# A change to a kernel

A Trainium2 kernel in raw Bass. Each change is traced through the code before it is run; then its result is given, and at the end why.

## The inputs

From the reference program:

~~~python
kernel_name = 'mk_xattn_seq_d2_seqx_r4_78b9ad'
~~~

The reference program's inputs, by name, type and shape:

~~~text
x: float32 [16, 128, 512]
ctx_2048: float32 [16, 128, 512]
L0_xattn_ln1_w: float32 [512]
L0_xattn_ln1_b: float32 [512]
L0_xattn_ln2_w: float32 [512]
L0_xattn_ln2_b: float32 [512]
L0_xattn_maa_x: float32 [512]
L0_xattn_maa_w1: float32 [512, 160]
L0_xattn_maa_w2: float32 [5, 32, 512]
L0_xattn_maa_stack: float32 [5, 512]
L0_xattn_time_decay: float32 [512]
L0_xattn_decay_w1: float32 [512, 64]
L0_xattn_decay_w2: float32 [64, 512]
L0_xattn_faaaa: float32 [32, 16]
L0_xattn_Wr: float32 [512, 512]
L0_xattn_Wk: float32 [512, 512]
L0_xattn_Wv: float32 [512, 512]
L0_xattn_Wg: float32 [512, 512]
L0_xattn_Wo: float32 [512, 512]
L0_xattn_gn_w: float32 [512]
L0_xattn_gn_b: float32 [512]
L0_xattn_ffn_maa_k: float32 [512]
L0_xattn_ffn_maa_r: float32 [512]
L0_xattn_ffn_Wk: float32 [512, 512]
L0_xattn_ffn_Wr: float32 [512, 512]
L0_xattn_ffn_Wv: float32 [512, 512]
L1_xattn_ln1_scale: float32 [512]
L1_xattn_ln1_offset: float32 [512]
L1_xattn_wq1: float32 [512, 2048]
L1_xattn_bq1: float32 [2048]
L1_xattn_wk1: float32 [512, 2048]
L1_xattn_bk1: float32 [2048]
L1_xattn_wv1: float32 [512, 2048]
L1_xattn_bv1: float32 [2048]
L1_xattn_wo1: float32 [2048, 512]
L1_xattn_bo1: float32 [512]
L1_xattn_bias_k1: float32 [1, 1, 16, 128]
L1_xattn_bias_v1: float32 [1, 1, 16, 128]
L1_xattn_ln2_scale: float32 [512]
L1_xattn_ln2_offset: float32 [512]
L1_xattn_wq2: float32 [512, 2048]
L1_xattn_bq2: float32 [2048]
L1_xattn_wk2: float32 [512, 2048]
L1_xattn_bk2: float32 [2048]
L1_xattn_wv2: float32 [512, 2048]
L1_xattn_bv2: float32 [2048]
L1_xattn_wo2: float32 [2048, 512]
L1_xattn_bo2: float32 [512]
L1_xattn_bias_k2: float32 [1, 1, 16, 128]
L1_xattn_bias_v2: float32 [1, 1, 16, 128]
L1_xattn_ln_mlp_scale: float32 [512]
L1_xattn_ln_mlp_offset: float32 [512]
L1_xattn_w_fc1: float32 [512, 2048]
L1_xattn_b_fc1: float32 [2048]
L1_xattn_w_fc2: float32 [2048, 512]
L1_xattn_b_fc2: float32 [512]
~~~

## The kernel

This version passes the check below. Parts that the changes do not touch are left out, as marked.

~~~python
import math
from contextlib import ExitStack
import numpy as np
import concourse.bass as bass
from concourse import mybir
ALU = mybir.AluOpType
ACT = mybir.ActivationFunctionType
AX = mybir.AxisListType.X
F32 = mybir.dt.float32
FR = mybir.dt.float32r
P = 128
B, L, E = 16, 128, 512
EC = E // P
NQ = B // 4
QT = 4 * L
# ... lines 16 to 24 left out
VEC = {n: i * EC for i, n in enumerate(VEC_NAMES)}
# ... lines 26 to 33 left out
def mm3(pe, out, lhs, rhs, first, last):
    pe.matmul(out, lhs[0], rhs[0], start=first, stop=False)
    pe.matmul(out, lhs[0], rhs[1], start=False, stop=False)
    return pe.matmul(out, lhs[1], rhs[0], start=False, stop=last)
# ... lines 38 to 45 left out
def layernorm_dve(v, x4, xn4, stats, mv, std, rstd, bn_done, stats_ready, std_ready, xn0_ready, n, link):
# ... lines 47 to 49 left out
    for b in range(4):
        v.tensor_scalar(xn4[:, b, :], x4[:, b, :], mv[:, b, 0:1], rstd[:, b:b + 1], ALU.subtract,
                        ALU.mult).then_inc(xn0_ready, 1)
def time_mix(nc, io, x2, common):
    MIX = [None, 1, 2, 0, 3, 4]
    STEPS = 32
    with ExitStack() as ctx:
# ... lines 57 to 67 left out
        vec, ident, eps, xq, xres, raw = [common[n] for n in ("vec", "ident", "eps", "xq", "xres", "raw")]
# ... lines 69 to 82 left out
        lora2p = sb("lora2p", [96, 5, E], FR)
# ... lines 84 to 100 left out
        h5 = sb("h5", [P, QT])
# ... lines 102 to 104 left out
        rr, packed = shared("rr", [P, EC, QT], "packed", [96, 4, QT])
        kk, h5_split = shared("kk", [P, EC, 4, L + 1], "h5_split", [P, 4, QT])
# ... lines 107 to 112 left out
        first_in, const_in = sem("first_in"), sem("const_in")
        wv_in, wkr_in, spread_in, late_in = sem("wv_in"), sem("wkr_in"), sem("spread_in"), sem("late_in")
        w_hi_ready, w_ready = sem("w_hi_ready"), sem("w_ready")
# ... lines 116 to 122 left out
        lora_full, lora_out, hl_hi, hl_lo = sem("lora_full"), sem("lora_out"), sem("hl_hi"), sem("hl_lo")
        pack_in = [sem("pack_in%d" % s) for s in range(3)]
# ... lines 125 to 134 left out
        y_ready, wo_full = sem("y_ready"), sem("wo_full")
        def flat(tile):
            return tile[:, :, :, :].rearrange("p a b c -> p (a b c)")[:, 0:4 * QT].rearrange("p (a b) -> p a b", a=4)
        def place(j, c):
            return (j - 1) * 4 + c if j < 3 else 16 + c if j == 4 else 8 + 2 * c + (j == 5)
        def quad3(ap):
            return ap.rearrange("p (b t) -> p b t", b=4)
        state = [flat(xn)[:, 0:2, :], flat(xn)[:, 2:4, :]]
        prod = [xf[:, 0:2, :], xf[:, 2:4, :], sx[:, 0:2, :], sx[:, 2:4, :]]
        h4 = ew[0:LORA, :]
        xnT = [vb[:, c, :] for c in range(EC)]
        gn = [pj[0], pj[0], pj[0], mx[1]]
        head_sum = grs
        raw_lora2 = wd[:].rearrange("p c b t -> p c (b t)")[0:96, :, :]
        raw_lora2_last = flat(vv)[0:96, 2:3, :]
        FIRST = (("vec", vec), ("ident", ident), ("prev1", prev), ("lora1", lora1), ("dec1", dec1))
        N_FIRST = 16 * len(FIRST)
# ... lines 152 to 157 stand in the diff
            def load_x(q, b):
                sp.dma_start(xq[:, b, :], io["x"][bass.ds(q * 4 + b, 1)].rearrange("a t e -> (a t) e")).then_inc(x_in[b // 3], 16)
            for b in range(4):
                load_x(0, b)
            for name, tile in FIRST:
                sp.dma_start(tile[:], io[name]).then_inc(first_in, 16)
            sp.dma_start(wv[:], io["l0w"][0]).then_inc(wv_in, 16)
            sp.dma_start(raw_lora2, io["lora2r"][:, 0:4, :]).then_inc(spread_in, 16)
            sp.dma_start(raw_lora2_last, io["lora2r"][:, 4:5, :]).then_inc(spread_in, 16)
            for name, tile in CONSTS:
                sp.dma_start(tile[:], io[name]).then_inc(const_in, 16)
            def store(q):
                sp.wait_ge(res_added, q * 4 + 4)
                sp.dma_start(x2[bass.ds(q * 4, 4)].rearrange("b t e -> t b e"), xres[:]).then_inc(x2_out, 16)
            def load_rows(q):
                sp.wait_ge(xn0_ready, q * 4)
                for b in range(4):
                    load_x(q, b)
            def load_states(q):
                if q > 0:
# ... lines 178 to 186 stand in the diff
                sp.wait_ge(x2_out, q * 16 + 16)
                sp.dma_start(xres[:], io["x"][bass.ds(q * 4, 4)].rearrange("b t e -> t b e")).then_inc(res_in, 16)
                if q < NQ - 2:
                    load_rows(q + 2)
                if q < NQ - 1:
                    load_states(q + 1)
                    store(q)
            sp.wait_ge(xn0_ready, NQ * 4)
            sp.dma_start(xq[:], x2[0:4].rearrange("b t e -> t b e")).then_inc(x_in[0], 16)
            sp.dma_start(common["prev0"][:], io["prev0"]).then_inc(cm_first_in, 16)
            for w, (full, count) in enumerate(((v_full, NQ * 4), (k_full, NQ * 4), (r_full, NQ * 4))):
                sp.wait_ge(full, count)
                sp.dma_start((wv, wk, wr)[w], io["l0w"][5 + w]).then_inc(cm_first_in, 16)
            store(NQ - 1)
        @block.gpsimd
        def _(gp):
            gp.memset(eps[:], EPS).then_inc(ready, 1)
            gp.memset(rest[:], 0.0).then_inc(x2_out, 16)
            def pack(s, m):
                hi, lo = (h5_split[32 * m:32 * m + 32, 0, :], h5_split[32 * m:32 * m + 32, 1, :]) if m < 4 else (
                    h5_split[0:LORA, 2, :], h5_split[0:LORA, 3, :])
                for k, part in enumerate((hi, hi, lo)):
                    gp.dma_start(packed[32 * k:32 * k + 32, s % 4, :], part).then_inc(pack_in[min(s, 2)], 16)
            def receptance_key(q, f):
# ... lines 211 to 218 left out
                gp.tensor_tensor(quad3(h5[:]), quad3(rr[:, f, :]), kk[:, f, :, 1:L + 1], ALU.mult).then_inc(rk_ready, 1)
            def value_lo(q, c):
                gp.wait_ge(v_hi_ready, q * 3 + c)
                gp.tensor_tensor(quad3(v_lo[:, c % 2, :]), vv[:, c, :, 0:L], quad3(v_hi[:, c % 2, :]), ALU.subtract).then_inc(v_split_ready, 1)
            def bonus(q, f):
                gp.wait_ge(bonus_out, q * 4 + (f + 1))
                if f < 2 and q > 0:
                    gp.wait_ge(cent_full, q * 4)
                gp.tensor_tensor(quad3(bb[:, f % 2, :]), quad3(ew[:]), vv[:, f, :, 1:L + 1], ALU.mult).then_inc(bonus_used, 1)
            def gate_mix(q, c):
                gp.wait_ge(xg_mixed, q * 4 + (c + 1))
                gp.tensor_tensor(xg[:, c, :], xg[:, c, :], sx[:, c, :], ALU.mult).then_inc(xg_ready, 1)
                gp.wait_ge(xg_ready, q * 8 + (2 * c + 1))
                gp.tensor_tensor(quad3(xg[:, c, :]), quad3(xg[:, c, :]), xn[:, c, :, 1:L + 1], ALU.add).then_inc(xg_ready, 1)
            def add_bonus(q, f):
                gp.wait_ge(att_ready, q * 4 + (f + 1))
                gp.wait_ge(bonus_used, q * 8 + (f * 2 + 2 if f < 3 else 6))
                gp.tensor_tensor(h5[:], h5[:], bb[:, f % 2, :], ALU.add).then_inc(bonus_used, 1)
            gp.wait_ge(w_ready, 1)
            gp.memset(wd[:], 0.0).then_inc(ready, 1)
# ... lines 239 to 246 stand in the diff
                pack(4, MIX[5])
                if q == 0:
# ... lines 249 to 255 stand in the diff
                gp.wait_ge(xf_ready, q * 20 + 20)
                receptance_key(q, 0)
                for t in range(STEPS):
                    if t >= 4:
                        gp.wait_ge(rs_used, q * STEPS + (t - 3))
                    gp.wait_ge(scanned, q * (3 * STEPS) + 3 * (t + 1))
                    g = t // 8
                    gp.tensor_tensor(prod[t % 4], state[t % 2], rr[:, g:g + 1, :].broadcast_to([P, 2, QT]), ALU.mult).then_inc(rs_ready, 1)
                    for f in reversed(range(EC)):
                        if t == 8 * f - 1:
                            receptance_key(q, f)
                        if t == 8 * f + 2:
                            bonus(q, f)
                        if t == 8 * f + 10:
                            add_bonus(q, f)
                        if f > 0 and t == 8 * f - 4:
# ... lines 272 to 274 left out
        def _(act):
            def roots(q):
                act.wait_ge(stats_ready, q + 1)
                act.activation(std[:, :], mv[:, :, 1], ACT.Sqrt, bias=eps[:]).then_inc(std_ready, 1)
# ... lines 279 to 284 left out
                act.wait_ge(xnT_full, q * 4 + (c + 1))
                act.activation(xn[:, c, :, 1:L + 1], quad3(xnT[c]), ACT.Identity,
                               bias=vec[:, VEC["ln1_b"] + c:VEC["ln1_b"] + c + 1],
                               scale=vec[:, VEC["ln1_w"] + c:VEC["ln1_w"] + c + 1]).then_inc(xn_ready, 1)
            def attended(q, f):
                act.wait_ge(rs_used, q * STEPS + 8 * (f + 1))
                if f < 3:
                    act.wait_ge(bonus_full, q * 4 + (f + 2))
                act.activation(h5[:], mx[f % 2][:], ACT.Copy).then_inc(att_ready, 1)
            def square(q, f):
                act.wait_ge(cent_full, q * 4 + (f + 1))
                if f < 3:
                    act.wait_ge(bonus_used, q * 8 + (2 * f + 2))
                act.activation(ew[:], mx[f % 2][:], ACT.Square).then_inc(cent_out, 1)
                w = VEC["gn_w"] + f
                act.activation(vv[:, f, :, 1:L + 1], quad3(mx[f % 2][:]), ACT.Identity, scale=vec[:, w:w + 1]).then_inc(cent_out, 1)
            def deviation(q, f):
# ... lines 302 to 307 stand in the diff
                act.activation(h5_split[:, 0, :], h5[:], ACT.Copy).then_inc(hl_hi, 1)
                act.wait_ge(lora_full, q * 3 + 2)
# ... lines 310 to 319 stand in the diff
            def body(q, first, last=False):
                def decay(f):
                    act.wait_ge(decay_full, q * 4 + (f + 1))
                    if first and f == 0:
                        act.wait_ge(ready, 2)
                    if f > 0:
                        act.wait_ge(decay_out, q * 8 + 2 * f)
                    else:
                        act.wait_ge(hl_lo, q * 2 + 2)
                    col = VEC["time_decay"] + f
                    act.activation(ew[:], pj[(1 + f) % 2][:], ACT.Exp, bias=vec[:, col:col + 1]).then_inc(decay_out, 1)
                    act.wait_ge(decay_out, q * 8 + (2 * f + 1))
                    act.activation(wd[:, f, :, 1:L], quad3(ew[:])[:, :, 0:L - 1], ACT.Exp, scale=-1.0).then_inc(decay_out, 1)
                def value(f):
                    act.wait_ge(v_full, q * 4 + (f + 1))
                    if first and f == 0:
                        act.wait_ge(pad_ready, 1)
                    act.activation(vv[:, f, :, 1:L + 1], quad3(pj[1][:]), ACT.Copy).then_inc(v_free, 1)
                def receptance(f):
                    act.wait_ge(r_full, q * 4 + (f + 1))
                    if f == 0:
                        act.wait_ge(mx_full, q * 20 + 20)
                    act.activation(rr[:, f, :], pj[1][:], ACT.Copy).then_inc(r_free, 1)
                def key(f):
# ... lines 344 to 350 stand in the diff
                    act.activation(quad3(v_hi[:, c % 2, :]), vv[:, c, :, 0:L], ACT.Copy).then_inc(v_hi_ready, 1)
                def bonus(f):
                    act.wait_ge(bonus_full, q * 4 + (f + 1))
                    act.activation(ew[:], pj[0][:], ACT.Copy).then_inc(bonus_out, 1)
                def gate(f):
                    act.wait_ge(g_full, q * 4 + (f + 1))
                    act.activation(gg[:, f, :], pj[1][:], ACT.Silu).then_inc(g_ready, 1)
                def gate_mix(c):
                    act.wait_ge(mx_full, q * 20 + (place(5, c) + 1))
                    if c == 0 and not first:
                        act.wait_ge(g_full, q * 4)
                    s = VEC["stack%d" % MIX[5]] + c
                    act.activation(xg[:, c, :], mx[1][:], ACT.Identity, bias=vec[:, s:s + 1]).then_inc(xg_mixed, 1)
                decay(0)
                decay(1)
                gate_mix(0)
                gate_mix(1)
# ... lines 368 to 372 left out
                if first:
                    act.wait_ge(const_in, N_CONST)
                    act.activation(spread_r[:], spread_v[:], ACT.Copy).then_inc(w_hi_ready, 1)
                key(0)
                act.wait_ge(s0_in, q * 16 + 16)
                for t in range(STEPS):
                    act.wait_ge(vb_full, q * STEPS + (t + 1))
                    d = 2 * (t % 8)
                    act.activation(vb[:, 2 * (t % 2):2 * (t % 2) + 2, 0:QT:L], s0[:, t // 8, d:d + 2, :], ACT.Copy).then_inc(s0_set, 1)
                    if t == 1:
                        receptance(0)
                    for f in range(EC):
# ... lines 385 to 400 left out
                            deviation(q, f)
                        if not last and t == (20, 22, 24, 28)[f]:
                            norm_apply(q + 1, f)
                    if not last and t == 15:
                        roots(q + 1)
            def joint(q):
                for c in range(EC):
                    if c < 2:
                        act.wait_ge(rs_ready, q * STEPS + (STEPS - 1 + c))
                    normalised(q + 1, c)
                attended(q, 3)
                square(q, 3)
                deviation(q, 3)
                front(q + 1, False)
            def closing(q):
                attended(q, 3)
                roots(NQ)
# ... lines 418 to 423 stand in the diff
            act.wait_ge(first_in, N_FIRST)
            for c in range(EC):
                normalised(0, c)
            front(0, True)
            body(0, True)
            joint(0)
            with act.Fori(1, NQ - 1) as q:
                body(q, False)
                joint(q)
            body(NQ - 1, False, True)
            closing(NQ - 1)
        @block.vector
        def _(v):
            def norm_stats(q, b):
                if b == 0:
                    v.wait_ge(x_in[0], q * 48 + 48)
                elif b == 3:
# ... lines 441 to 455 left out
            def shift(q):
# ... lines 457 to 460 left out
                for c in range(EC):
                    v.wait_ge(xn_ready, q * 4 + (c + 1))
                    v.tensor_tensor(quad3(sx[:, c, :]), xn[:, c, :, 0:L], xn[:, c, :, 1:L + 1], ALU.subtract).then_inc(sx_ready, 1)
# ... lines 464 to 467 left out
            def mix(q, j, c, first=False):
                s = VEC["stack%d" % MIX[j]] + c
                n, own = place(j, c), (j - 1) * 4 + c + 1
                if j > 1 and c == 0 and not first:
# ... lines 472 to 478 left out
            def mixes(q, j, first=False):
                for c in range(EC):
                    mix(q, j, c, first)
            def hidden_lo(q):
                v.wait_ge(hl_hi, q * 2 + 1)
                v.tensor_tensor(h5_split[:, 1, :], h5[:], h5_split[:, 0, :], ALU.subtract).then_inc(hl_lo, 1)
            def hidden_lo_last(q):
                v.wait_ge(hl_hi, q * 2 + 2)
                v.tensor_tensor(h5_split[0:LORA, 3, :], h4, h5_split[0:LORA, 2, :], ALU.subtract).then_inc(hl_lo, 1)
# ... lines 488 to 504 left out
            def body(q, first, last=False):
                for c in range(EC):
                    mix(q, 4, c, first)
                    if first:
                        norm_stats(q + 1, c)
                if first:
# ... lines 511 to 514 left out
                for t in range(STEPS):
# ... lines 516 to 521 left out
                    v.tensor_tensor(pair4, pair4, kk[:, g:g + 1, :, 0:L].broadcast_to([P, 2, 4, L]), ALU.mult).then_inc(scanned, 1)
# ... lines 523 to 533 left out
                    if not last and t == 17:
                        norm_scale(q + 1)
                    if not last and t == 18:
# ... lines 537 to 561 left out
            def next_rows():
# ... lines 563 to 568 left out
                for b in range(4):
                    v.tensor_scalar(xq[:, b, :], xq[:, b, :], mv[:, b, 0:1], rstd[:, b:b + 1], ALU.subtract,
                                    ALU.mult).then_inc(cm_first_in, 1)
            def closing(q):
                gated(q, 2)
                next_rows()
                inverse(q, 3)
                gated(q, 3)
                residual(q)
            v.memset(std[:], 1.0)
            for b in range(4):
                norm_stats(0, b)
            norm_gather(0)
            norm_scale(0)
            norm_shift(0)
            v.wait_ge(first_in, N_FIRST)
            shift(0)
            v.wait_ge(const_in, N_CONST)
# ... lines 587 to 597 stand in the diff
            body(0, True)
            joint(0)
            for q in range(1, NQ - 1):
                body(q, False)
                joint(q)
            body(NQ - 1, False, True)
            closing(NQ - 1)
        @block.tensor
        def _(pe):
            def mix(q, j, c):
                n = place(j, c)
                if j == 5 and c > 0 or j == 4 and c == 1:
                    pe.wait_ge(xg_mixed, q * 4 + (c if j == 5 else 4))
# ... lines 611 to 617 stand in the diff
                for b in range(4):
                    ins = pe.transpose(xnT[c][:, b * P:(b + 1) * P], xa[:, b, c * P:(c + 1) * P], ident[:])
                ins.then_inc(xnT_full, 1)
            def lora(q, k, c):
                pe.wait_ge(xf_ready, q * 20 + (c + 1))
                rows = (P, LORA)[k]
                ins = pe.matmul(pj[1 - k][0:rows, :], lora1[:, c, k * P:k * P + rows], xf[:, c, :], start=c == 0, stop=c == EC - 1)
                if c == EC - 1:
                    ins.then_inc(lora_full, 1)
            def decay_in(q, c):
                if c == 0:
                    pe.wait_ge(lora_out, q * 3 + 1)
                pe.wait_ge(xf_ready, q * 20 + (4 + c + 1))
                ins = pe.matmul(pj[1][:], dec1[:, c, :], xf[:, c, :], start=c == 0, stop=c == EC - 1)
                if c == EC - 1:
                    ins.then_inc(lora_full, 1)
            def accumulate(q, t):
# ... lines 635 to 643 left out
            def centred(q, f):
                pe.wait_ge(bonus_used, q * 8 + (2 * f + 3 if f < 3 else 8))
                pe.matmul(mx[f % 2][:], centre[:], h5[:], start=True, stop=True).then_inc(cent_full, 1)
# ... lines 647 to 665 left out
            def decays(q, f):
# ... lines 667 to 670 left out
                for k in range(2):
                    pe.matmul(pj[(1 + k) % 2][:], dec2[64 * k:64 * k + 64, (f + k) * P:(f + k + 1) * P], h5[64 * k:64 * k + 64, :],
                              start=True, stop=True).then_inc(decay_full, 1)
            def body(q, first):
                def bonus(f):
                    pe.wait_ge(rk_ready, q * 4 + (f + 1))
                    if f == 0:
                        pe.wait_ge(decay_out, q * 8 + 8)
                        if first:
                            pe.wait_ge(w_ready, 1)
# ... lines 681 to 684 left out
                    pe.matmul(pj[0][:], head_sum_u[:, f, :], h5[:], start=True, stop=True).then_inc(bonus_full, 1)
                def spread(t):
# ... lines 687 to 689 left out
                    if t == 0:
                        pe.wait_ge(v_free, q * 4 + 1)
                        if not first:
                            pe.wait_ge(res_added, q * 4)
                    elif t > 0 and t % 8 == 0:
                        pe.wait_ge(v_split_ready, q * 3 + g)
                        if first and g == 1:
                            pe.wait_ge(w_hi_ready, 3)
# ... lines 698 to 701 left out
                            k = 32 * (2 * (t % 2) + e)
                            ins = pe.matmul(vb[:, 2 * (t % 2) + e, :], spread_v[k:k + 32, u, :], vv[k:k + 32, 0, :, 0:L], start=True, stop=True)
                    else:
                        for part in (v_hi, v_lo):
                            for e in range(2):
                                k = 32 * (2 * (t % 2) + e)
                                ins = pe.matmul(vb[:, 2 * (t % 2) + e, :], spread_r[k:k + 32, u, :], part[k:k + 32, g % 2, :],
                                                start=part is v_hi, stop=part is v_lo)
                    ins.then_inc(vb_full, 1)
                def project(w, x, f, chunks, full):
                    for c in chunks:
                        ins = pe.matmul(pj[1][:], w[:, c, f * P:(f + 1) * P], x[:, c, :], start=c == 0, stop=c == EC - 1)
                    if EC - 1 in chunks:
                        ins.then_inc(full, 1)
                def value(f, chunks):
                    if 0 in chunks:
                        if f == 0:
# ... lines 719 to 725 stand in the diff
                            pe.wait_ge(g_ready, q * 4 + (f - 1))
                    project(wv, xv, f, chunks, v_full)
                def key(f, chunks):
                    if 0 in chunks:
                        pe.wait_ge(v_free, q * 4 + (f + 1))
                        if f == 0:
                            pe.wait_ge(xf_ready, q * 20 + 16)
                            if first:
                                pe.wait_ge(wkr_in, 32)
                    project(wk, xk, f, chunks, k_full)
                def receptance(f, chunks):
                    if 0 in chunks:
                        pe.wait_ge(k_free, q * 4 + (f + 1))
                        if f == 0:
                            pe.wait_ge(xf_ready, q * 20 + 20)
                    project(wr, xr, f, chunks, r_full)
                def gate(f, chunks):
                    if 0 in chunks:
# ... lines 744 to 749 left out
                        if first and f == 0:
# ... lines 751 to 791 left out
            def joint(q):
# ... lines 793 to 804 left out
                lora(n, 0, 0)
                centred(q, 3)
                lora(n, 0, 1)
                variance(q, 3)
                lora(n, 0, 2)
                first_output(q, 2)
                lora(n, 0, 3)
                unpacks(q, 3)
                pe.wait_ge(y_ready, q * 8 + 6)
                lora(n, 1, 0)
                lora(n, 1, 1)
                first_output(q, 3)
                lora(n, 1, 2)
                lora(n, 1, 3)
# ... lines 819 to 835 left out
                mix(n, 2, 3)
                output(q, 2, 0)
                output(q, 2, 1)
                decays(n, 0)
                mix(n, 3, 0)
                mix(n, 5, 0)
                output(q, 2, 2)
                output(q, 2, 3)
                mix(n, 3, 1)
                mix(n, 5, 1)
                output(q, 3, 0)
                decays(n, 2)
                output(q, 3, 1)
                mix(n, 3, 2)
                mix(n, 5, 2)
                output(q, 3, 2)
                output(q, 3, 3)
# ... lines 853 to 861 stand in the diff
                mix(0, 1, 1)
                mix(0, 1, 2)
                decay_in(0, 0)
                mix(0, 1, 3)
                decay_in(0, 1)
                mix(0, 2, 0)
                decay_in(0, 2)
                mix(0, 2, 1)
                decay_in(0, 3)
                mix(0, 2, 2)
                mix(0, 2, 3)
                decays(0, 0)
                mix(0, 3, 0)
                mix(0, 5, 0)
                mix(0, 3, 1)
                mix(0, 5, 1)
                decays(0, 2)
# ... lines 879 to 897 left out
            pe.wait_ge(first_in, N_FIRST)
# ... lines 899 to 906 left out
def channel_mix(nc, io, x2, x3, common, early):
    with ExitStack() as ctx:
# ... lines 909 to 914 left out
        vec, ident, eps, prev, xq, xres = [common[n] for n in ("vec", "ident", "eps", "prev0", "xq", "xres")]
# ... lines 916 to 933 left out
        first_in, x2_out, x3_out = common["cm_first_in"], common["x2_out"], common["x3_out"]
        N_FIRST = 16 * 4 + 4
        w_hi_ready, w_ready = sem("w_hi_ready"), sem("w_ready")
# ... lines 937 to 946 left out
        def _(sp):
            sp.wait_ge(x2_out, NQ * 16 + 16)
            def load_and_store(q, more):
                if more:
                    if isinstance(q, int):
# ... lines 952 to 957 left out
                if not more:
# ... lines 959 to 963 left out
                    sp.dma_start(early["sv"][:], io["wv"][0]).then_inc(early["wv_in"], 16)
# ... lines 965 to 976 left out
        def _(act):
            def split_w(j):
                act.wait_ge(first_in, N_FIRST)
                act.activation(w_hi[:, j], raw[j][:], ACT.Copy).then_inc(w_hi_ready, 1)
            def roots(q):
                act.wait_ge(stats_ready, q + 1)
                act.activation(std[:, :], mv[:, :, 1], ACT.Sqrt, bias=eps[:]).then_inc(std_ready, 1)
# ... lines 984 to 989 left out
            def mix_hi(q, j):
                for c in range(EC):
                    act.wait_ge(xf_ready, q * 8 + (4 * j + c + 1))
                    act.activation(x_hi[j][:, c, :], xf[j][:, c, :], ACT.Copy).then_inc(hi_ready, 1)
            def square(q):
# ... lines 995 to 997 left out
                for c in range(EC):
                    act.wait_ge(k2_ready, q * 4 + (c + 1))
                    act.activation(k2_hi[:, c, :], xf[0][:, c, :], ACT.Copy).then_inc(k2_hi_ready, 1)
# ... lines 1001 to 1010 left out
            act.wait_ge(w_ready, 3)
# ... lines 1012 to 1022 left out
        def _(v):
            def split_w(j):
                v.wait_ge(w_hi_ready, j + 1)
                v.tensor_tensor(w_lo[:, j], raw[j][:], w_hi[:, j], ALU.subtract).then_inc(w_ready, 1)
# ... lines 1027 to 1037 left out
            def shift(q):
                v.tensor_copy(xn[:, :, :, 0], prev[:, :, bass.ds(q * 4, 4)]).then_inc(prev_ready, 1)
                v.wait_ge(prev_ready, q + 1)
                for c in range(EC):
                    v.wait_ge(xn_ready, q * 4 + (c + 1))
                    v.tensor_tensor(sx[:, c, :].rearrange("p (b t) -> p b t", b=4), xn[:, c, :, 0:L],
                                    xn[:, c, :, 1:L + 1], ALU.subtract).then_inc(sx_ready, 1)
            def mix(q, j, name):
# ... lines 1046 to 1051 left out
                for c in range(EC):
                    v.wait_ge(hi_ready, q * 8 + (4 * j + c + 1))
                    v.tensor_tensor(x_lo[j][:, c, :], xf[j][:, c, :], x_hi[j][:, c, :], ALU.subtract).then_inc(split_ready, 1)
            def first_mix():
                v.tensor_copy(xn[:, :, :, 0], prev[:, :, 0:4]).then_inc(prev_ready, 1)
                v.wait_ge(prev_ready, 1)
                for c in range(EC + 1):
                    if c < EC:
                        v.wait_ge(xn_ready, c + 1)
                        v.tensor_tensor(sx[:, c, :].rearrange("p (b t) -> p b t", b=4), xn[:, c, :, 0:L],
                                        xn[:, c, :, 1:L + 1], ALU.subtract).then_inc(sx_ready, 1)
# ... lines 1063 to 1067 left out
                    if c > 0:
                        v.wait_ge(hi_ready, c)
                        v.tensor_tensor(x_lo[0][:, c - 1, :], xf[0][:, c - 1, :], x_hi[0][:, c - 1, :], ALU.subtract).then_inc(split_ready, 1)
            def square(q):
# ... lines 1072 to 1074 left out
                for c in range(EC):
                    v.wait_ge(k2_hi_ready, q * 4 + (c + 1))
                    v.tensor_tensor(k2_lo[:, c, :], xf[0][:, c, :], k2_hi[:, c, :], ALU.subtract).then_inc(k2_split_ready, 1)
# ... lines 1078 to 1086 left out
            v.wait_ge(first_in, N_FIRST)
# ... lines 1088 to 1105 left out
        def _(pe):
# ... lines 1107 to 1135 left out
            transpose(xq, first_in, [N_FIRST] * 4)
            pe.wait_ge(xn_ready, 4)
            pe.wait_ge(w_ready, 1)
# ... lines 1139 to 1145 left out
            with pe.Fori(0, NQ - 1) as q:
                pe.wait_ge(w_ready, 2)
# ... lines 1148 to 1150 left out
                pe.wait_ge(w_ready, 3)
# ... lines 1152 to 1155 left out
def cross_attend(nc, io, x3, out, common, early):
# ... lines 1157 to 1167 left out
    with ExitStack() as ctx:
# ... lines 1169 to 1180 left out
        vec, ident, eps = common["vec"], common["ident"], common["eps"]
# ... lines 1182 to 1199 left out
        for h, n in enumerate(("ca_xres1", "raw")):
# ... lines 1201 to 1216 left out
        uT = [[alias("u%d_%s" % (i, part), [P, QT], at[n] + (4096, 6144)[k], FR) for k, part in enumerate(("hi", "lo"))]
              for i, n in enumerate(("xq", "xres"))]
# ... lines 1219 to 1224 left out
        const_in, dv_in, wk_in, wv_in, c_in = [early[n] for n in ("const_in", "dv_in", "wk_in", "wv_in", "c_in")]
# ... lines 1226 to 1247 left out
        class Unit:
            def __init__(self, h, st, g, quad):
# ... lines 1250 to 1261 left out
                self.last = isinstance(g, int) and (h, st, g, quad) == (1, 1, G - 1, 1)
# ... lines 1263 to 1280 left out
        def more_sums(C):
            return not isinstance(C.g, int) or C.g == 1
# ... lines 1283 to 1292 left out
        def whole(engine, first, second, plain_slot, slot, turn, mlp_turn, mlp_second, mlp_slot, mlp_last):
            first()
# ... lines 1295 to 1310 left out
        def _(sp):
# ... lines 1312 to 1345 left out
            for h in range(2):
                for i in range(16):
# ... lines 1348 to 1353 left out
                    if more:
                        sp.wait_ge(wv_split, kv + 1)
                        sp.dma_start(sv[:], io["wv"][(kv + 1) % 16]).then_inc(wv_in, 16)
# ... lines 1357 to 1392 left out
        def _(gp):
            def value_bias(i):
# ... lines 1395 to 1397 left out
                gp.tensor_tensor(dv[:], bvr[:, 0, :], bvr[:, 1, :], ALU.subtract).then_inc(dv_ready, 1)
# ... lines 1399 to 1406 left out
            def weight_sums(C):
# ... lines 1408 to 1414 left out
                gp.tensor_tensor(ws_raw[:, 1], ws_raw[:, 0], a11, ALU.subtract).then_inc(ws_step, 1)
                gp.tensor_tensor(ws[0][:, 1], ws_raw[:, 0], a11, ALU.subtract).then_inc(ws_step, 1)
                gp.wait_ge(ws_step, n + 3)
                gp.tensor_tensor(ws_raw[:, 2], a12, ws_raw[:, 1], ALU.subtract).then_inc(ws_step, 1)
                gp.tensor_tensor(ws[0][:, 2], a12, ws_raw[:, 1], ALU.subtract).then_inc(ws_step, 1)
                gp.wait_ge(ws_step, n + 6)
                gp.tensor_tensor(ws[1][:], ws_raw[:], ws[0][:], ALU.subtract).then_inc(ws_step, 1)
            def weight_sum_in_place(C):
                a11, a21 = sq[:, 0:2, 0:P], sq[:, 0:2, P:2 * P]
                hi, lo, raw = [t[:, 0:2, P:2 * P] for t in (wq[0], wq[1], wq_raw)]
                gp.tensor_tensor(raw, a11, a21, ALU.subtract).then_inc(ws_step, 1)
                gp.tensor_tensor(hi, a11, a21, ALU.subtract).then_inc(ws_step, 1)
                gp.wait_ge(ws_step, C.ws * 10 + 9)
                gp.tensor_tensor(lo, raw, hi, ALU.subtract).then_inc(ws_step, 1)
# ... lines 1429 to 1455 left out
        def _(act):
            def split_q(i, k):
                act.wait_ge(wq_in, (i + 1) * 16)
                act.activation(wq[0][:, :, k * P:(k + 1) * P], sq[:, :, k * P:(k + 1) * P], ACT.Copy).then_inc(wq_hi, 1)
            def split_q_fast(i):
                act.wait_ge(wq_in, (i + 1) * 16)
                act.activation(wq[0][:, 2:4, P:2 * P], sq[:, 2:4, P:2 * P], ACT.Copy).then_inc(wq_hi, 1)
            def p1_out(C, out, bank):
                act.wait_ge(fast_full, C.fast * 7 + 1)
                act.activation(out, ps[:, bank, 0:HALF], ACT.Copy).then_inc(p1_read, 1)
            def split_one(w, raw, w_in, w_hi, i):
                act.wait_ge(w_in, (i + 1) * 16)
                act.activation(w[0][:], raw[:], ACT.Copy).then_inc(w_hi, 1)
# ... lines 1469 to 1472 left out
            def rows_hi(C):
# ... lines 1474 to 1477 left out
                act.activation(t12[C.h][0][:, C.quad], t12_raw[C.h][:, C.quad], ACT.Copy).then_inc(t_hi, 1)
                act.wait_ge(t_raw, C.rows * 4 + 3)
                act.activation(t4[0][:, C.quad], t4_raw[:, C.quad], ACT.Copy).then_inc(t_hi, 1)
                act.wait_ge(t_raw, C.rows * 4 + 4)
                act.activation(h2[0][:, 0:2, at:at + HALF], third(C), ACT.Copy).then_inc(t_hi, 1)
# ... lines 1483 to 1498 left out
            def roots(ln):
                act.wait_ge(stats_ready, ln)
                act.activation(std[:, :], mv[:, :, 1], ACT.Sqrt, bias=eps[:]).then_inc(std_ready, 1)
            def norm_hi(ln, st, quad):
# ... lines 1503 to 1507 left out
                for c in range(EC):
# ... lines 1509 to 1512 left out
                    act.activation(h2[0][:, c, quad * QT:(quad + 1) * QT], lt[:, c, :], ACT.Copy).then_inc(h_hi, 1)
            def ctx_hi(n):
                quad = n % 2
                act.wait_ge(c_in[quad], n // 2 * 16 + 16)
                act.activation(c2[0][:, :, quad * QT:(quad + 1) * QT], xres[1][:, quad * 4:quad * 4 + 4, :], ACT.Copy).then_inc(c_hi, 1)
            def first():
# ... lines 1519 to 1521 left out
                for c in range(EC):
                    act.activation(c2[0][:, c, 0:QT], xres[1][:, c, :], ACT.Copy).then_inc(c_hi, 1)
                split_one(wv, sv, wv_in, wv_hi, 0)
# ... lines 1525 to 1548 left out
            def plain_slot(A, C):
                exps(A, 0)
                query_out(C, 0, BANK_Q)
                if C.quad == 0:
                    split_one(wv, sv, wv_in, wv_hi, C.wkv)
# ... lines 1554 to 1568 left out
            def slot(A, C):
                exps(A, 0)
                if C.quad == 0:
                    split_one(wv, sv, wv_in, wv_hi, C.wkv)
# ... lines 1573 to 1585 left out
                if C.last:
                    exps(C, 0)
                context_hi(A, 0)
                if C.quad == 1 and not C.last:
                    split_one(wk, sk, wk_in, wk_hi, C.wkv + 1)
                context_hi(A, 1)
                if C.last:
                    exps(C, 1)
            def turn(A, C):
                exps(A, 0)
                key_out(C, 0)
                split_one(wv, sv, wv_in, wv_hi, C.wkv)
# ... lines 1598 to 1605 left out
            def mlp_turn(A, C, M):
                if C is not None:
# ... lines 1608 to 1610 left out
                    split_one(wv, sv, wv_in, wv_hi, C.wkv)
# ... lines 1612 to 1617 left out
            def gelus(M, k):
                act.wait_ge(q_full, M.plain + (k + 1))
                if not (isinstance(M.g, int) and M.m == 0 and k == 0):
# ... lines 1621 to 1625 left out
                act.activation(M.u[k][0][:], gelu[:, k, :], ACT.Copy).then_inc(gelu_step, 1)
# ... lines 1627 to 1654 left out
            whole(act, first, second, plain_slot, slot, turn, mlp_turn, mlp_second, mlp_slot, mlp_last)
        @block.vector
        def _(v):
            def split_q(i, k):
                v.wait_ge(wq_hi, i * 2 + (k + 1))
                v.tensor_tensor(wq[1][:, :, k * P:(k + 1) * P], sq[:, :, k * P:(k + 1) * P], wq[0][:, :, k * P:(k + 1) * P],
                                ALU.subtract).then_inc(wq_split, 1)
            def split_q_fast(i):
                v.wait_ge(wq_hi, i * 2 + 2)
                v.tensor_tensor(wq[1][:, 2:4, P:2 * P], sq[:, 2:4, P:2 * P], wq[0][:, 2:4, P:2 * P], ALU.subtract).then_inc(wq_split, 1)
# ... lines 1665 to 1689 left out
            def row_raws(C):
# ... lines 1691 to 1700 left out
                v.tensor_tensor(one, b12, b11, ALU.subtract).then_inc(t_raw, 1)
                v.wait_ge(t_raw, n + 1)
                v.tensor_tensor(two, b22, one, ALU.subtract).then_inc(t_raw, 1)
                v.wait_ge(t_raw, n + 2)
                v.tensor_tensor(t4_raw[:, C.quad], b21, two, ALU.subtract).then_inc(t_raw, 1)
            def third_raw(C):
# ... lines 1707 to 1710 left out
                v.tensor_tensor(third(C), lt[:, 2:4, HALF:QT], lt[:, 0:2, HALF:QT], ALU.subtract).then_inc(t_raw, 1)
            def rows_lo(C, parts=(0, 1, 2)):
# ... lines 1713 to 1716 left out
                for part in parts:
                    lo, raw, hi = pieces[part]
                    v.wait_ge(t_hi, C.rows * 3 + (part + 1))
                    v.tensor_tensor(lo, raw, hi, ALU.subtract).then_inc(t_split, 1)
            def split_one(w, raw, w_hi, w_split, i):
                v.wait_ge(w_hi, i + 1)
                v.tensor_tensor(w[1][:], raw[:], w[0][:], ALU.subtract).then_inc(w_split, 1)
            def value_out(C, i):
                v.wait_ge(v_full, C.n * 2 + (i + 1))
                v.wait_ge(dv_ready, C.wkv + 1)
                v.tensor_tensor(vT[C.quad][:, 2 * i:2 * i + 2, :], ps[:, BANK_O + i, :].rearrange("p (b m) -> p b m", b=2),
                                dv[:].rearrange("p (a m) -> p a m", a=1).broadcast_to([P, 2, 256]), ALU.subtract).then_inc(v_out, 1)
# ... lines 1729 to 1748 left out
            def context_lo(A, hd):
                v.wait_ge(ct_hi, A.n * 2 + (hd + 1))
                v.scalar_tensor_tensor(out=cT[hd][1][:], in0=ps[:, CTX_BANKS[hd], :], scalar=head_col(A, "bias_v", hd),
                                       in1=cT[hd][0][:], op0=ALU.add, op1=ALU.subtract).then_inc(ct_split, 1)
# ... lines 1753 to 1769 left out
            def norm_apply(ln, h, quad):
# ... lines 1771 to 1776 left out
                for b in range(4):
                    v.tensor_scalar(lt[:, b, :], xres[h][:, quad * 4 + b, :], mv[:, b, 0:1], rstd[:, b:b + 1], ALU.subtract,
                                    ALU.mult).then_inc(xn0_ready, 1)
            def norm_lo(ln, st, quad, U, added=0):
# ... lines 1781 to 1784 left out
                for c in range(EC):
# ... lines 1786 to 1788 left out
                    v.tensor_tensor(h2[1][:, c, quad * QT:(quad + 1) * QT], lt[:, c, :], h2[0][:, c, quad * QT:(quad + 1) * QT],
                                    ALU.subtract).then_inc(h_split, 1)
            def ctx_lo(n):
                v.wait_ge(c_hi, n + 4)
                quad = n % 2
                v.tensor_tensor(c2[1][:, :, quad * QT:(quad + 1) * QT], xres[1][:, quad * 4:quad * 4 + 4, :],
                                c2[0][:, :, quad * QT:(quad + 1) * QT], ALU.subtract).then_inc(c_split, 1)
            def first():
                C = Unit(0, 0, 0, 0)
                split_one(wk, sk, wk_hi, wk_split, 0)
                for c in range(EC):
                    v.wait_ge(c_hi, c + 1)
                    v.tensor_tensor(c2[1][:, c, 0:QT], xres[1][:, c, :], c2[0][:, c, 0:QT], ALU.subtract).then_inc(c_split, 1)
# ... lines 1802 to 1865 left out
            def slot(A, C):
# ... lines 1867 to 1887 left out
                if C.last:
# ... lines 1889 to 1933 left out
            def gelu_lo(M, k):
                v.wait_ge(gelu_step, M.m * 4 + (2 * k + 2))
                v.tensor_tensor(M.u[k][1][:], gelu[:, k, :], M.u[k][0][:], ALU.subtract).then_inc(u_split, 1)
# ... lines 1937 to 2004 left out
            whole(v, first, second, plain_slot, slot, turn, mlp_turn, mlp_second, mlp_slot, mlp_last)
        @block.tensor
        def _(pe):
            def query(C, hd, bank):
                pe.wait_ge(q_out, C.n * 2 + (hd if bank == BANK_Q else 0))
                pe.wait_ge(wq_split, C.wq * 2 + (hd + 1))
                for c in range(EC):
                    if isinstance(C.g, int) and C.g == 0:
# ... lines 2013 to 2073 left out
            def context(A, hd):
                pe.wait_ge(pt_in[hd], A.n * 16 + 16)
                pe.wait_ge(v_out, A.n * 2 + 2)
                if not (isinstance(A.g, int) and A.n == 0):
# ... lines 2078 to 2082 left out
            def outputs(U, lhs, w, values=None, batches=range(4)):
                pe.wait_ge(wo_split, w + 1)
                for b in batches:
                    if values is not None and b < 2:
                        pe.wait_ge(v_out, values + (b - 1))
                    if b > 0 or not (isinstance(U.g, int) and U.o == 0):
# ... lines 2089 to 2105 left out
            def first():
# ... lines 2107 to 2154 left out
            def slot(A, C):
# ... lines 2156 to 2163 left out
                if C.last:
# ... lines 2165 to 2170 left out
                if C.last:
# ... lines 2172 to 2176 left out
            def hidden(M, k):
                pe.wait_ge(wq_split, M.wq * 2 + (k + 1))
                for c in range(EC):
                    if isinstance(M.g, int) and M.g == 0:
# ... lines 2181 to 2228 left out
            whole(pe, first, second, plain_slot, slot, turn, mlp_turn, mlp_second, mlp_slot, mlp_last)
def build(nc, io, out):
    x2 = nc.dram_tensor("x2_dram", (B, L, E), F32, kind="Internal").ap()
    x3 = nc.dram_tensor("x3_dram", (B, L, E), F32, kind="Internal").ap()
    with ExitStack() as whole:
# ... lines 2234 to 2241 left out
        common = {"vec": sb("vec", [P, NV]), "ident": sb("ident", [P, P]), "eps": sb("eps", [P, 1]),
# ... lines 2243 to 2246 left out
        early = {"hv": sb("ca_hv", [P, 11 * NH]), "ctx": placed("ca_xres1", [P, 8, E]), "sk": sb("ca_sk", [P, EC, 256]),
                 "sv": sb("ca_sv", [P, EC, 256]), "bvr": sb("ca_bvr", [P, 2, 256]),
                 "c_in": [sem("c_in%d" % quad) for quad in range(2)],
                 "wk_in": sem("wk_in"), "wv_in": sem("wv_in"), "dv_in": sem("dv_in"), "const_in": sem("const_in"),
# ... lines 2251 to 2320 left out
~~~

## The check

Each version is built for the chip and then run in the instruction-level simulator with its race detector on. The run must end, and the outputs must be finite and agree with the reference within bounds. A version can fail by a data race, a semaphore race, a deadlock, NaN or inf, wrong values, a read of memory that it has not written, or a refusal by the build. The simulator fills memory that was never written with NaN and refuses most reads of bytes that still belong to an earlier tile.

## Change 1, to the kernel above

~~~diff
--- before.py
+++ after.py
@@ -152,6 +152,13 @@
         CONSTS = (("head_sum", head_sum), ("centre", centre), ("head_mean4", head_mean4), ("unpack", unpack), ("pick_k", pick_k), ("spread_v", spread_v),
                   ("dec2", dec2))
         N_CONST = 16 * len(CONSTS)
+        def packs_landed(eng, q, s, last=True):
+            if isinstance(q, int) and q == 0:
+                eng.wait_ge((first_in, spread_in, wv_in)[s], (N_FIRST + 48, 32 + 48, 16 + 96)[s])
+                if s == 2 and last:
+                    eng.wait_ge(pack_in[2], 48)
+            else:
+                eng.wait_ge(pack_in[s], q * (48, 48, 144)[s] + (0, 0, 48)[s])
         block = ctx.enter_context(nc.Block())
         @block.sync
         def _(sp):
@@ -178,9 +185,15 @@
                     sp.wait_ge(s0_set, q * STEPS)
                 sp.dma_start(s0[:], io["s0"][bass.ds(q, 1)].rearrange("a p c d b -> (a p) c d b")).then_inc(s0_in, 16)
             load_states(0)
+            load_rows(1)
+            sp.wait_ge(hl_hi, 1)
+            sp.wait_ge(hl_lo, 1)
+            for s in range(4):
+                m = 32 * MIX[s + 1]
+                for k, part in enumerate((0, 0, 1)):
+                    sp.dma_start(packed[32 * k:32 * k + 32, s, :].bitcast(F32), h5_split[m:m + 32, part, :].bitcast(F32)).then_inc((first_in, spread_in, wv_in)[min(s, 2)], 16)
             sp.dma_start(wk[:], io["l0w"][1]).then_inc(wkr_in, 16)
             sp.dma_start(wr[:], io["l0w"][2]).then_inc(wkr_in, 16)
-            load_rows(1)
             sp.dma_start(wg[:], io["l0w"][3]).then_inc(late_in, 16)
             sp.dma_start(wo[:], io["l0w"][4]).then_inc(late_in, 16)
             for q in range(NQ):
@@ -239,8 +252,9 @@
             for q in range(NQ):
                 gp.wait_ge(hl_hi, q * 2 + 1)
                 gp.wait_ge(hl_lo, q * 2 + 1)
-                for s in range(4):
-                    pack(s, MIX[s + 1])
+                if q > 0:
+                    for s in range(4):
+                        pack(s, MIX[s + 1])
                 gp.wait_ge(hl_hi, q * 2 + 2)
                 gp.wait_ge(hl_lo, q * 2 + 2)
                 gp.wait_ge(mx_full, q * 20 + 4)
@@ -249,7 +263,7 @@
                     gp.wait_ge(w_hi_ready, 2)
                     gp.memset(vv[:, :, :, 0:1], 0.0).then_inc(pad_ready, 1)
                 for s in range(3):
-                    gp.wait_ge(pack_in[s], (q + 1) * (48, 48, 144)[s])
+                    packs_landed(gp, q, s)
                 gp.memset(kk[:, :, :, 0:1], 1.0).then_inc(pad_ready, 1)
                 for c in range(EC):
                     gate_mix(q, c)
@@ -302,6 +316,10 @@
                 act.wait_ge(var_full, q * 4 + (f + 1))
                 act.activation(grs[:], gn[f][:, 0:P], ACT.Sqrt, bias=eps[:]).then_inc(gstd_ready, 1)
             def front(q, first):
+                if first:
+                    act.wait_ge(spread_in, 32)
+                    act.activation(lora2p[:, 0:4, :], raw_lora2, ACT.Copy).then_inc(w_hi_ready, 1)
+                    act.activation(lora2p[:, 4:5, :], raw_lora2_last, ACT.Copy).then_inc(w_hi_ready, 1)
                 act.wait_ge(lora_full, q * 3 + 1)
                 act.activation(h5[:], pj[1][:], ACT.Tanh).then_inc(lora_out, 1)
                 act.wait_ge(lora_out, q * 3 + 1)
@@ -310,10 +328,6 @@
                 act.activation(h4, pj[0][0:LORA, :], ACT.Tanh).then_inc(lora_out, 1)
                 act.wait_ge(lora_out, q * 3 + 2)
                 act.activation(h5_split[0:LORA, 2, :], h4, ACT.Copy).then_inc(hl_hi, 1)
-                if first:
-                    act.wait_ge(spread_in, 32)
-                    act.activation(lora2p[:, 0:4, :], raw_lora2, ACT.Copy).then_inc(w_hi_ready, 1)
-                    act.activation(lora2p[:, 4:5, :], raw_lora2_last, ACT.Copy).then_inc(w_hi_ready, 1)
                 act.wait_ge(lora_full, q * 3 + 3)
                 act.wait_ge(hl_lo, q * 2 + 1)
                 act.activation(h5[:], pj[1][:], ACT.Tanh).then_inc(lora_out, 1)
@@ -344,7 +358,7 @@
                     act.wait_ge(k_full, q * 4 + (f + 1))
                     if f == 0:
                         for s in range(3):
-                            act.wait_ge(pack_in[s], (q + 1) * (48, 48, 144)[s])
+                            packs_landed(act, q, s)
                     act.activation(kk[:, f, :, 1:L + 1], quad3(pj[1][:]), ACT.Copy).then_inc(k_free, 1)
                 def value_hi(c):
                     act.wait_ge(v_free, q * 4 + (c + 1))
@@ -418,6 +432,7 @@
                 square(q, 3)
                 deviation(q, 3)
             act.wait_ge(ready, 1)
+            act.activation(h5[:, 0:1], eps[:], ACT.Sqrt)
             roots(0)
             for b in range(4):
                 norm_apply(0, b)
@@ -587,11 +602,12 @@
             for f in range(EC):
                 u = VEC["faaaa"] + f
                 v.tensor_scalar(head_sum_u[:, f, :], head_sum[:], vec[:, u:u + 1], None, ALU.mult)
+            v.wait_ge(w_hi_ready, 2)
+            v.tensor_tensor(lora2p[32:64, 0:2, :], raw_lora2[32:64, 0:2], lora2p[32:64, 0:2, :], ALU.subtract)
             hidden_lo(0)
+            v.tensor_tensor(lora2p[32:64, 2:4, :], raw_lora2[32:64, 2:4], lora2p[32:64, 2:4, :], ALU.subtract)
+            v.tensor_tensor(lora2p[32:64, 4:5, :], raw_lora2_last[32:64], lora2p[32:64, 4:5, :], ALU.subtract).then_inc(w_ready, 1)
             hidden_lo_last(0)
-            v.wait_ge(w_hi_ready, 2)
-            v.tensor_tensor(lora2p[32:64, 0:4, :], raw_lora2[32:64], lora2p[32:64, 0:4, :], ALU.subtract)
-            v.tensor_tensor(lora2p[32:64, 4:5, :], raw_lora2_last[32:64], lora2p[32:64, 4:5, :], ALU.subtract).then_inc(w_ready, 1)
             mixes(0, 1)
             mixes(0, 2, True)
             mixes(0, 3, True)
@@ -611,7 +627,7 @@
                 elif n >= 2:
                     pe.wait_ge(xf_ready, q * 20 + (4 + (n - 1 if n < 9 else 8 if n == 9 else 8 + c if j == 3 else 12 if c == 0 else 11 + c)))
                 if c == 0:
-                    pe.wait_ge(pack_in[min(j - 1, 2)], (q + 1) * (48, 48, 144)[min(j - 1, 2)])
+                    packs_landed(pe, q, min(j - 1, 2), j == 5)
                 pe.matmul(mx[n % 2][:], lora2p[:, j - 1, c * P:(c + 1) * P], packed[:, (j - 1) % 4, :], start=True, stop=True).then_inc(mx_full, 1)
             def transposes(q, c):
                 pe.wait_ge(xn0_ready, q * 4 + 4)
@@ -719,7 +735,7 @@
                             pe.wait_ge(decay_out, q * 8 + 5)
                             pe.wait_ge(xf_ready, q * 20 + 12)
                             if first:
-                                pe.wait_ge(wv_in, 16)
+                                pe.wait_ge(wv_in, 16 + 96)
                         elif f == 1:
                             pe.wait_ge(r_free, q * 4 + 1)
                         else:
@@ -853,9 +869,9 @@
             def opening():
                 for c in range(EC):
                     transposes(0, c)
-                for c in range(EC):
-                    lora(0, 0, c)
-                    lora(0, 1, c)
+                for k in range(2):
+                    for c in range(EC):
+                        lora(0, k, c)
                 pe.wait_ge(const_in, N_CONST)
                 pe.wait_ge(w_ready, 1)
                 mix(0, 1, 0)
~~~

### Trace

1. Hunks in order.
 - H1 adds `packs_landed`: for int q == 0 it waits `first_in`/`spread_in`/`wv_in` at (128, 80, 112), plus `pack_in[2]` 48 when `last`; otherwise `pack_in[s]` at q*(48,48,144)+(0,0,48).
 - H2 (sync): `load_rows(1)` moves ahead of wk and wr; waits on `hl_hi` and `hl_lo`; twelve DMAs from `h5_split` to `packed`, both bitcast to F32, on the three load semaphores.
 - H3 and H4 (gpsimd): `pack(0..3)` only for q > 0; the kk memset uses `packs_landed`.
 - H5 and H6 (act front): the `lora2p` copies move ahead of the first Tanh.
 - H7 (act key): `packs_landed`.
 - H8 (act): a Sqrt of `eps` into `h5[:, 0:1]`.
 - H9 (vector): `lora2p` subtractions split and placed around `hidden_lo`.
 - H10 (PE mix): `packs_landed(pe, q, min(j-1,2), j == 5)`.
 - H11 (PE value): `wv_in` 16 becomes 112.
 - H12 (PE opening): lora loops become k outer, c inner.

2. Counts for q = 0. FIRST has five loads, so `N_FIRST` = 80; s=0 adds 3*16 = 48, giving 128. `spread_in` has two raw loads, 32, plus 48 = 80. `wv_in` has one load, 16; `min(s, 2)` sends s=2 and s=3 there, 96 more, giving 112. Each new target equals the total of every increment on its semaphore, so no subset can meet it. This also covers the Trainium skill's warning (DMA descriptors page) that DMAs sharing a semaphore can pass an intermediate threshold early.

3. Can the added increments meet the old, smaller waits? The waits at 80 on `first_in` stand on act before `normalised(0, c)`, on vector before `shift(0)`, and on PE before its opening. The pack DMAs follow `sp.wait_ge(hl_hi, 1)` and `sp.wait_ge(hl_lo, 1)`. `hl_hi` 1 follows act's first Tanh, which follows PE's lora; `hl_lo` 1 comes from vector's `hidden_lo(0)`. All three waits therefore precede the first added increment.

4. The same for `spread_in`: would act's wait at 32 be met by pack increments? In the old position it stood after `hl_hi` 2, and sync's wait on `hl_hi` 1 would not have put it before the packs. H5 puts `act.wait_ge(spread_in, 32)` at the head of `front`, ahead of the `hl_hi` increment. That move closes it. For `wv_in`, the shown PE waits all ask for 112; the old 16 is replaced in H11. Lines 116-134 and some PE lines are left out, so an unseen wait cannot be excluded.

5. `pack_in` arithmetic for later q. `pack_in[0]` and `pack_in[1]` receive nothing at q=0, then 48 per q: q=1 asks 48, q=3 asks 144, each the running total. `pack_in[2]` gets 48 at q=0 from pack 4, then 144 per q: q=1 asks 144+48 = 192 = 48+144; q=3 asks 480 = 48+3*144. PE's `mix(n, ...)` in `joint(0)` has n = 1, an int but not 0, so the else branch serves it. In a `Fori`, q is not an int and the expression is q times a constant plus a constant, like existing waits.

6. Does any wait at q=0 need pack 4 too early? PE order: mix j=1 (128), j=2 (80), j=3 (`wv_in` 112, `last` False), then j=5 (`pack_in[2]` 48). Pack 4 waits `mx_full` 4, which are the j=1 mixes at places 0 to 3. Those do not need pack 4. j=4 also passes `last` False and reads slot 3, filled on `wv_in`. j=5 reads slot 0, the pack 4 data. No cycle, and the right data at each slot.

7. Pack contents. Old: `MIX[s + 1]` = 1, 2, 0, 3 for s = 0..3, rows 32*m, parts hi, hi, lo at destination rows 0, 32, 64. New: `m = 32 * MIX[s + 1]`, parts (0, 0, 1), same rows and slot. Slices are [32, 512] on both sides. The source bytes are `h5_split` planes 0 and 1, written by act's Copy (`hl_hi` 1) and `hidden_lo` (`hl_lo` 1), both awaited.

8. Is a sync-queue DMA legal here? The skill's DMA page restricts casting transfers to GpSimd and says a float32r destination always casts; both sides carry `.bitcast(F32)`, so it is a plain copy with no cast. The values were already written as hi and lo by compute engines, and the bits travel unchanged. Dtypes at lines 102-105 are left out, and the skill does not say whether the builder checks the producer of a float32r matmul operand. This remains a small build risk, not a finding.

9. Overwrites of the pack sources and slots. `h5_split` shares space with kk. The kk memset on gpsimd runs `packs_landed` over s = 0, 1, 2, requiring 128, 80, 112 and pack 4; act's `key(0)` does likewise. All fifteen DMAs are covered. Slot 0 is rewritten by pack 4 only after `mx_full` 4, after PE saw 128. `packed` shares with rr, whose writer waits `mx_full` 20.

10. Deadlock through the sync queue: it now blocks on `xn0_ready` 4, then `hl_hi` 1 and `hl_lo` 1, before issuing wk, wr, wg and wo. `hl_hi` 1 needs x(0), FIRST, and raw lora2 for act's new early wait; all were issued earlier, CONSTS too (vector waits `const_in` first). Vector's new `w_hi_ready` 2 before `hidden_lo` needs act's copies, now ahead of `hl_hi`. wk is first needed at `key`, later. The states load for q=0 skips its wait. No cycle is found.

11. H9: `lora2p[32:64, 0:2]`, `2:4`, `4:5` together cover 0:5, and inputs and output start at partition 32. Only the last one increments `w_ready`, as the final subtraction; vector is in order. wd and the tail of vv hold the raw data: `flat(vv)` 1024..1535 contains pad columns such as 8*129 = 1032, which gpsimd's memset zeroes. That memset waits `w_hi_ready` 2, which does not cover vector's read, but the earlier `gp.wait_ge(w_ready, 1)` before the loop does. wd's memset stands behind the same wait. Act's second Tanh into h5 waits `hl_lo` 1, so `hidden_lo`'s read is safe.

12. H8: `eps` is written by the memset that raises `ready` to 1, which act awaits. The output `h5[:, 0:1]` has no increment; the next h5 writer is act's full Tanh. Act is strict FIFO, and the later `std_ready` increment in `roots(0)` leads through vector and PE to `lora_full` 1, awaited before Tanh. The whole of h5 is overwritten, so the scratch value never survives. `head_sum_u` uses the same shape of ordering, a later increment covering an earlier write.

13. H12: k=0 fills pj[1], c 0..3, then k=1 fills pj[0]. `lora_full` still counts pj[1] as 1 and pj[0] as 2. Act may read pj[1] while PE writes pj[0], which are separate tiles. `decay_in` rewrites pj[1] behind `lora_out` 1, unchanged.

14. H2's `load_rows(1)` keeps `sp.wait_ge(xn0_ready, 4)`, so xq(0) is consumed before reload; its x_in totals are unchanged.

15. No fault emerges. The riskiest access is the new sync DMA of `packed` and `h5_split` on reused semaphores; `packs_landed` with full totals and the moved `act.wait_ge(spread_in, 32)` close it. Remaining doubt lies in the float32r bitcast at build and in unseen waits. The forecast is a pass.

Verdict before the run: it passes the check (chance of passing: 84 in 100).

### Result

The version passed the check.

## Why change 1 passed

A near version read memory that it had not written, or went out of bounds:

~~~text
RuntimeError: Attempt to read data for sbuf tensor tm_kk (id: 50) accessed memory that's potentially conflicting with
  - tm_h5_split_50 (line 63, 
~~~

From that version to this one:

~~~diff
--- before.py
+++ after.py
@@ -153,4 +153,11 @@
                   ("dec2", dec2))
         N_CONST = 16 * len(CONSTS)
+        def packs_landed(eng, q, s, last=True):
+            if isinstance(q, int) and q == 0:
+                eng.wait_ge((first_in, spread_in, wv_in)[s], (N_FIRST + 48, 32 + 48, 16 + 96)[s])
+                if s == 2 and last:
+                    eng.wait_ge(pack_in[2], 48)
+            else:
+                eng.wait_ge(pack_in[s], q * (48, 48, 144)[s] + (0, 0, 48)[s])
         block = ctx.enter_context(nc.Block())
         @block.sync
@@ -185,5 +192,5 @@
                 m = 32 * MIX[s + 1]
                 for k, part in enumerate((0, 0, 1)):
-                    sp.dma_start(rr[32 * k:32 * k + 32, s, :], flat(kk)[m:m + 32, part, :]).then_inc(pack_in[min(s, 2)], 16)
+                    sp.dma_start(packed[32 * k:32 * k + 32, s, :].bitcast(F32), h5_split[m:m + 32, part, :].bitcast(F32)).then_inc((first_in, spread_in, wv_in)[min(s, 2)], 16)
             sp.dma_start(wk[:], io["l0w"][1]).then_inc(wkr_in, 16)
             sp.dma_start(wr[:], io["l0w"][2]).then_inc(wkr_in, 16)
@@ -257,5 +264,5 @@
                     gp.memset(vv[:, :, :, 0:1], 0.0).then_inc(pad_ready, 1)
                 for s in range(3):
-                    gp.wait_ge(pack_in[s], (q + 1) * (48, 48, 144)[s])
+                    packs_landed(gp, q, s)
                 gp.memset(kk[:, :, :, 0:1], 1.0).then_inc(pad_ready, 1)
                 for c in range(EC):
@@ -352,5 +359,5 @@
                     if f == 0:
                         for s in range(3):
-                            act.wait_ge(pack_in[s], (q + 1) * (48, 48, 144)[s])
+                            packs_landed(act, q, s)
                     act.activation(kk[:, f, :, 1:L + 1], quad3(pj[1][:]), ACT.Copy).then_inc(k_free, 1)
                 def value_hi(c):
@@ -621,5 +628,5 @@
                     pe.wait_ge(xf_ready, q * 20 + (4 + (n - 1 if n < 9 else 8 if n == 9 else 8 + c if j == 3 else 12 if c == 0 else 11 + c)))
                 if c == 0:
-                    pe.wait_ge(pack_in[min(j - 1, 2)], (q + 1) * (48, 48, 144)[min(j - 1, 2)])
+                    packs_landed(pe, q, min(j - 1, 2), j == 5)
                 pe.matmul(mx[n % 2][:], lora2p[:, j - 1, c * P:(c + 1) * P], packed[:, (j - 1) % 4, :], start=True, stop=True).then_inc(mx_full, 1)
             def transposes(q, c):
@@ -729,5 +736,5 @@
                             pe.wait_ge(xf_ready, q * 20 + 12)
                             if first:
-                                pe.wait_ge(wv_in, 16)
+                                pe.wait_ge(wv_in, 16 + 96)
                         elif f == 1:
                             pe.wait_ge(r_free, q * 4 + 1)
~~~

The most fragile place is the new sync-queue pack, since kk and `h5_split` are declared over shared space, as are rr and `packed`. At that moment the bytes belong to `h5_split`, written by act's Copy and by `hidden_lo`. The line that keeps it right is `sp.dma_start(packed[...].bitcast(F32), h5_split[m:m + 32, part, :].bitcast(F32))`.

The near version issued the same copy as `rr[...]` from `flat(kk)[m:m + 32, part, :]`. Its message refuses a read for `tm_kk` that conflicts with `tm_h5_split_50`, so it names both sides of that pair. The deciding rule, that bytes are read under the tile that holds them, comes from the message and the stated check.

The bitcasts keep both sides F32. The DMA page ties a cast to GpSimd and says a float32r destination always casts. That avoiding a cast was why the near version borrowed kk and rr is likely, not shown.

The near version also kept `pack_in` for these DMAs; its run stopped earlier, so that choice is not run. In the passing version the counts close: 80 + 48 = 128, 32 + 48 = 80, 16 + 96 = 112. Act's `spread_in` 32 wait now stands before `hl_hi` 1, so pack increments cannot meet it. kk is overwritten only after `packs_landed`.

On a chip. No chip run of this version is shown, and a pass in the simulator leaves that open.

The trace in hindsight. The forecast was right. Steps 7 and 9 decided it: the copy reads `h5_split` after its writers, and kk's writers wait for all 12 + 3 = 15 DMAs. Steps 2 to 4 close the reused semaphores. The trace does not ask under which tile name the shared bytes are read, which is what broke the near version.

Step 4 is false in "Lines 116-134" being left out: the markers cover 116 to 122 and 125 to 134, and the two lines between them, with `hl_hi` and `pack_in`, are printed. Step 11 is false in "the tail of vv": `flat(vv)[0:96, 2:3, :]` is elements 1024 to 1535 of 2064, which is not the end. Step 8 is loose in "Dtypes at lines 102-105 are left out": the marker covers 102 to 104, and the `rr, packed = shared(...)` line is printed, though without a dtype.

The pass settles step 8's doubt for the build: the bitcast operands were accepted. Steps 4 and 8 rested on left-out lines, as each says.

To carry over. When a DMA of shared SBUF bytes moves to a queue that cannot cast, check that it names the tile that currently holds the bytes and bitcasts it, rather than borrowing the other alias; then recount every wait on each semaphore it reuses.
